# A change to a kernel

A Trainium2 kernel in raw Bass. Each change is traced through the code before it is run; then its result is given, and at the end why.

## The inputs

From the reference program:

~~~python
kernel_name = 'mk_vit_tower_cls_d1_tok_img256_r4_ca5121'
~~~

The reference program's inputs, by name, type and shape:

~~~text
x: float32 [128, 64, 64, 3]
cls_tok: float32 [1, 1, 64]
L0_tok_fc0_w: float32 [3, 32]
L0_tok_fc0_b: float32 [32]
L0_tok_sw0: float32 [32, 32, 20, 20]
L0_tok_cw0: float32 [32, 32]
L0_tok_cb0: float32 [32]
L0_tok_sw1: float32 [32, 32, 20, 20]
L0_tok_cw1: float32 [32, 32]
L0_tok_cb1: float32 [32]
L0_tok_sw2: float32 [32, 32, 20, 20]
L0_tok_cw2: float32 [32, 32]
L0_tok_cb2: float32 [32]
L0_tok_sw3: float32 [32, 32, 20, 20]
L0_tok_cw3: float32 [32, 32]
L0_tok_cb3: float32 [32]
L0_tok_fc1_w: float32 [32, 64]
L0_tok_fc1_b: float32 [64]
L0_tok_fc2_w: float32 [64, 1]
L0_tok_fc2_b: float32 [1]
L0_attn_in_w: float32 [64, 64]
L0_attn_in_b: float32 [64]
L0_attn_ln_g: float32 [64]
L0_attn_ln_b: float32 [64]
L0_attn_inproj_w: float32 [256, 64]
L0_attn_conv_w: float32 [128, 4]
L0_attn_conv_b: float32 [128]
L0_attn_xproj_w: float32 [48, 128]
L0_attn_dtproj_w: float32 [128, 16]
L0_attn_dtproj_b: float32 [128]
L0_attn_A_log: float32 [128, 16]
L0_attn_Dp: float32 [128]
L0_attn_outproj_w: float32 [64, 128]
L0_attn_out_w: float32 [64, 64]
L0_attn_out_b: float32 [64]
L0_attn_oln_g: float32 [64]
L0_attn_oln_b: float32 [64]
L0_ffn_gate_w: float32 [64, 16]
L0_ffn_gate_b: float32 [16]
L0_ffn_w1: float32 [16, 64, 128]
L0_ffn_b1: float32 [16, 128]
L0_ffn_w2: float32 [16, 128, 64]
L0_ffn_b2: float32 [16, 64]
L0_ffn_gamma: float32 [64]
L0_ffn_beta: float32 [64]
~~~

## The kernel

This version passes the check below. Parts that the changes do not touch are left out, as marked.

~~~python
import numpy as np
from contextlib import ExitStack
import concourse.bass as bass
from concourse import mybir
F32 = mybir.dt.float32
ACT = mybir.ActivationFunctionType
ALU = mybir.AluOpType
P = 128
B, H, W, CH, CIN = 128, 64, 64, 32, 3
M = 20
KR = 2 * M
CHUNK = 16
GI = 4
NG = CHUNK // GI
NCHUNK = B // CHUNK
LAYERS = 4
NB = 8
BC = 512
J = 4
KG = M // J
GX = NB * BC
DFT_N = 96
MIX_N = 2 * CHUNK
MIX_K = M // 2
FWD_C = [(0, 5), (5, 10), (10, 15), (15, 20), (20, 26), (26, CH)]
FC1 = 64
HALF = 64
def mixed_modes():
    order = []
    for slot in range(KG):
        for half in range(2):
            for j2 in range(2):
                if slot < KG - 1:
                    p, s = slot // 2, slot % 2
                    order.append(J * (2 * p + (s ^ half)) + 2 * s + j2)
                else:
                    order.append(J * slot + 2 * half + j2)
    return order
# ... lines 39 to 60 left out
def fno_program(nc, t, nchunk=NCHUNK):
    ctx = ExitStack()
    with ctx:
        def sb(name, shape):
            return ctx.enter_context(nc.sbuf_tensor(name, shape, F32))
        def sem(name):
            return ctx.enter_context(nc.semaphore(name))
# ... lines 68 to 79 left out
        fc1_bias = sb("fc1_bias", [P, 1])
        fc2_lhs = sb("fc2_lhs", [P, NB // 2, CH])
        fc2_bias = sb("fc2_bias", [P, 1])
        coords = sb("coords", [P, 2, NB // 2 * P])
        mix_w = sb("mix_w", [P, KG * M, HALF])
        S = sb("S", [P, 2, KG, CHUNK, HALF])
        D = sb("D", [P, CH, 2 * HALF])
        V = sb("V", [P, P, CH])
        x_T = sb("x_T", [P, CH, P])
        x_X = sb("x_X", [P, NG, GX])
        Y = sb("Y", [P, 2 * KR, CH])
# ... lines 91 to 94 left out
        ev = [ctx.enter_context(nc.psum_tensor(f"ev{i}", [P, BC], F32)) for i in range(4)]
        ga = [ctx.enter_context(nc.psum_tensor(f"ga{i}", [P, BC], F32)) for i in range(4)]
        N_EV, N_GA = len(ev), len(ga)
        cleared = sem("cleared")
        const_in = sem("const_in")
        bias_ready = sem("bias_ready")
        coords_in = [sem(f"coords_in{i}") for i in range(2)]
        mixw_in = sem("mixw_in")
        ev_ready = sem("ev_ready")
        ev_taken = sem("ev_taken")
        ga_ready = sem("ga_ready")
        ga_taken = sem("ga_taken")
        g1_used = sem("g1_used")
        wait_passed = sem("fno_wait_passed")
        pool_passed = sem("pool_passed")
        x_written = sem("x_written")
        xt_ready = sem("xt_ready")
        rows_ready = sem("rows_ready")
        stored = sem("stored")
        TURN_D, INV_T, TURN_X, FWD_W, FWD_H, MIX_T = 5, 8, 8, len(FWD_C), 2, KG * M // MIX_K
        TURN_V = TURN_S = TURN_X // 2
        INV_V = INV_S = INV_T // 2
        MIX_V = MIX_S = MIX_T // 2
        TURN_D0 = 3
        EV_FIRST = NG * (TURN_V + FWD_W + FWD_H)
        EV_MID = MIX_V + TURN_D0 + (NG - 1) * TURN_D + NG * (INV_V + TURN_V + FWD_W + FWD_H)
        EV_LAST = MIX_V + TURN_D0 + (NG - 1) * TURN_D + INV_V + (NG - 1) * INV_T + NG * (TURN_V + 1)
        EV_CHUNK = EV_FIRST + (LAYERS - 1) * EV_MID + EV_LAST
        GA_FIRST = NG * (NB + TURN_S)
        GA_MID = MIX_S + TURN_D - TURN_D0 + NG * (NB + TURN_S + INV_S)
        G1_T = 16
        GA_LAST = MIX_S + TURN_D - TURN_D0 + INV_S + NG * (NB + TURN_S + G1_T)
        GA_CHUNK = GA_FIRST + (LAYERS - 1) * GA_MID + GA_LAST
        XT_CHUNK = LAYERS * NG * NB
        def xt_done(kind, chunk, layer):
            return chunk * XT_CHUNK + (0 if kind == "first" else layer * (NG * NB) + NG * NB)
        def phases(eng, run):
            def chunk_phases(chunk):
                ev_c, ga_c = chunk * EV_CHUNK, chunk * GA_CHUNK
                run("first", chunk, ev_c, ga_c, None)
                with eng.Fori(0, LAYERS - 1) as layer:
                    run("mid", chunk, ev_c + layer * EV_MID + EV_FIRST, ga_c + layer * GA_MID + GA_FIRST, layer)
                run("last", chunk, ev_c + (EV_FIRST + (LAYERS - 1) * EV_MID), ga_c + (GA_FIRST + (LAYERS - 1) * GA_MID), LAYERS - 1)
            with eng.Fori(0, nchunk) as chunk:
                chunk_phases(chunk)
        zeroed = [fc0_rhs[:, :], inv_h[:, :], pw_all[:, :, :].rearrange("p a b -> p (a b)"),
                  fc2_lhs[:, :, :].rearrange("p a b -> p (a b)"),
                  mix_w[:, :, :].rearrange("p a b -> p (a b)"), D[:, :, :].rearrange("p a b -> p (a b)"),
                  S[:, :, :, :, :].rearrange("p a g b k -> p (a g b k)"), V[:, :, :].rearrange("p a b -> p (a b)"),
                  dc_bias[:, :, :].rearrange("p a b -> p (a b)")]
        block = ctx.enter_context(nc.Block())
        @block.gpsimd
        def _(pool):
            for tile in zeroed:
                pool.memset(tile, 0.0).then_inc(cleared, 1)
            pool.memset(coords[:, :, :].rearrange("p a n -> p (a n)"), 1.0).then_inc(cleared, 1)
            def run(kind, chunk, ev0, ga0, layer):
                if kind == "last":
                    return
                done = xt_done(kind, chunk, layer)
                for g in range(NG):
                    if kind == "first" and g:
                        pool.wait_ge(ev_ready, ev0 + (g - 1) * (TURN_V + FWD_W + FWD_H) + TURN_V + FWD_W)
                        pool.nop().then_inc(pool_passed, 1)
                    for i in range(NB):
                        bc, h0 = i % 2, 16 * (i // 2)
                        pool.wait_ge(x_written, done + NB * g + i + 1)
                        pool.nop().then_inc(pool_passed, 1)
                        blocks = x_X[:, g, 2 * BC * (i // 2):2 * BC * (i // 2) + 2 * BC]
                        pool.tensor_copy(x_T[:, :, H * bc + h0:H * bc + h0 + 16].rearrange("p c (s n) -> p c s n", n=2),
                                         blocks.rearrange("p (s a n c) -> p a c s n", s=8, a=2, n=2)[:, bc])\
                            .then_inc(xt_ready, 1)
            phases(pool, run)
        once = [(consts[:, :], t["dft"])]
        for b in range(2):
            once.append((inv_h[H * b:H * b + KR, H * b:H * b + H], t["dft"][0:KR, 3 * DFT_N:3 * DFT_N + H]))
            once.append((inv_w[W * b:W * b + KR, :], t["dft"][0:KR, 3 * DFT_N + P:3 * DFT_N + P + W]))
        for r in (0, HALF):
            for h in range(16):
                once.append((fc0_rhs[r + 3 * h:r + 3 * h + 3, CH * h:CH * h + CH], t["fc0_w"]))
            once.append((fc0_rhs[r + 48:r + 49, :].rearrange("p (h c) -> p h c", c=CH),
                         t["fc0_b"].rearrange("(a x c) -> a x c", a=1, x=1).to_broadcast([1, 16, CH])))
        for l in range(LAYERS):
            for q in range(J):
                n2 = q % 2
                once.append((pw_all[CH * q:CH * q + CH, l, CH * n2:CH * n2 + CH], t["cw"][l]))
            once.append((cb_raw[:, l:l + 1], t["cb"][l].rearrange("(c a) -> c a", a=1)))
        for q in range(J):
            once.append((fc1_w[CH * q:CH * q + CH, :], t["fc1_w"]))
        for q in range(2):
            once.append((fc1_bias[FC1 * q:FC1 * q + FC1, :], t["fc1_b"].rearrange("(f a) -> f a", a=1)))
            for i in range(NB // 2):
                once.append((fc2_lhs[FC1 * q:FC1 * q + FC1, i, 2 * i + q:2 * i + q + 1], t["fc2_w"]))
        once.append((fc2_bias[:, :], t["fc2_b"].rearrange("(a c) -> a c", a=1).to_broadcast([P, 1])))
        @block.sync
        def _(sp):
            sp.wait_ge(cleared, len(zeroed) + 1)
            sp.nop().then_inc(stored, 16)
            def load_coords(chunk, g):
                rows = t["coords"][bass.ds(chunk * NG + g, 1), :, :].rearrange("a p n -> (a p) n")
                for bc in range(2):
                    sp.dma_start(coords[HALF * bc:HALF * bc + 48, g % 2, :], rows[:, BC * bc:BC * bc + BC])\
                        .then_inc(coords_in[g % 2], 16)
            def load_mix(l):
                for j in range(J):
                    j2 = j % 2
                    sp.dma_start(mix_w[CH * j:CH * j + CH, :, CH * j2:CH * j2 + CH], t["sw"][l * J + j])\
                        .then_inc(mixw_in, 16)
            load_coords(0, 0)
            load_coords(0, 1)
            with nc.allow_non_contiguous_dma(reason="small weights, once"):
                for dst, src in once:
                    sp.dma_start(dst, src).then_inc(const_in, 16)
            load_mix(0)
            def chunk_loads(chunk, more):
                for g in range(2, NG):
                    sp.wait_ge(ga_taken, chunk * GA_CHUNK + (g - 2) * (NB + TURN_S) + NB + 1)
                    load_coords(chunk, g)
                if more:
                    for g in range(2):
                        sp.wait_ge(ga_taken, chunk * GA_CHUNK + (NG - 2 + g) * (NB + TURN_S) + NB + 1)
                        load_coords(chunk + 1, g)
                for l in range(1, LAYERS):
                    sp.wait_ge(ev_taken, chunk * EV_CHUNK + EV_FIRST + (l - 1) * EV_MID + MIX_V + 1)
                    load_mix(l)
                if more:
                    sp.wait_ge(ev_taken, chunk * EV_CHUNK + EV_FIRST + (LAYERS - 1) * EV_MID + MIX_V + 1)
                    load_mix(0)
                for g in range(NG):
                    sp.wait_ge(rows_ready, chunk * NG + g + 2)
                    rows = t["maps"][bass.ds(chunk * NG + g, 1), :, :].rearrange("a p n -> (a p n)")
                    rows = rows.rearrange("(b a i q n w) -> a n i q b w", b=2, a=2, i=NB, q=4, n=2)
                    for q in range(J):
                        sp.dma_start(rows[q // 2, q % 2], rows_out[CH * q:CH * q + NB, g, :]
                                     .rearrange("i (q b w) -> i q b w", q=4, b=2)).then_inc(stored, 16)
            if nchunk > 1:
                with sp.Fori(0, nchunk - 1) as chunk:
                    chunk_loads(chunk, True)
            chunk_loads(nchunk - 1, False)
            sp.wait_ge(stored, 16 * J * nchunk * NG + 16)
        @block.tensor
        def _(pe):
            pe.nop().then_inc(g1_used, 1)
            pe.wait_ge(const_in, 16 * len(once))
            pe.wait_ge(bias_ready, 1)
            def run(kind, chunk, ev0, ga0, layer):
                n = {"ev": 0, "ga": 0} if kind == "first" else {"ev": MIX_V, "ga": MIX_S}
                def ev_tile():
                    i = n["ev"]
                    pe.wait_ge(ev_taken, ev0 + max(i - N_EV + 1, 0) + 1)
                    n["ev"] += 1
                    return ev[i % N_EV]
                def ga_tile():
                    i = n["ga"]
                    pe.wait_ge(ga_taken, ga0 + max(i - N_GA + 1, 0) + 1)
                    n["ga"] += 1
                    return ga[i % N_GA]
                def ga_pair():
                    i = n["ga"]
                    pe.wait_ge(ga_taken, ga0 + max(i - N_GA + 2, 0) + 1)
                    n["ga"] += 2
                    passed()
                    return [ga[i % N_GA], ga[(i + 1) % N_GA]]
                def passed():
                    pe.nop().then_inc(wait_passed, 1)
                def mix_next():
                    nonlocal ev0, ga0
                    ev0, ga0 = (ev0 + EV_FIRST, ga0 + GA_FIRST) if kind == "first" else (ev0 + EV_MID, ga0 + GA_MID)
                    n["ev"] = n["ga"] = 0
                    to = 0 if kind == "first" else layer + 1
                    pe.wait_ge(mixw_in, (chunk * LAYERS + to + 1) * (16 * J))
                    def fifth(ps, k0, k, signal=None):
                        for jj in range(2):
                            h = slice(HALF * jj, HALF * jj + HALF)
                            last = pe.matmul(ps[h, MIX_N * k:MIX_N * k + MIX_N], mix_w[h, (KG - 1) * M + k0 + k, :],
                                             S[h, 0, KG - 1, :, 2 * (k0 + k):2 * (k0 + k) + 2], start=True, stop=True)
                        if signal is not None:
                            last.then_inc(signal, 1)
                    for p in range(2):
                        pairs = [(ev_tile(), ga_tile()) for _ in range(2)]
                        third = ev_tile() if p else ga_tile()
                        passed()
                        for a, pair in enumerate(pairs):
                            k0 = MIX_K * a
                            for k in range(MIX_K):
                                for jj, ps in enumerate(pair):
                                    row = slice(HALF * jj, HALF * jj + HALF)
                                    for cc in range(2):
                                        kg = 2 * p + (jj ^ cc)
                                        last = pe.matmul(ps[HALF * cc:HALF * cc + HALF, MIX_N * k:MIX_N * k + MIX_N],
                                                         mix_w[row, kg * M + k0 + k, :],
                                                         S[row, 0, kg, :, 2 * (k0 + k):2 * (k0 + k) + 2],
                                                         start=True, stop=True)
                                    if k == MIX_K - 1:
                                        last.then_inc(ga_ready if jj else ev_ready, 1)
                                if p == 0 and a == 0 and k == 0:
                                    pe.matmul(pair[0][:, 0:MIX_N], ident[0:CH, :], dc_bias[:, bass.ds(to, 1), :]
                                              .rearrange("p a b -> p (a b)"), start=False, stop=True,
                                              skip_group_check=True)
                                if k % 2:
                                    done = a == 1 and k == MIX_K - 1
                                    fifth(third, MIX_K * p, (MIX_K * a + k) // 2,
                                          (ev_ready if p else ga_ready) if done else None)
                def turn_d(g):
                    for i in range(TURN_D):
                        shared = g == 0 and i % 2
                        ps = ga_tile() if shared else ev_tile()
                        for s in range(4):
                            u = 4 * i + s
                            bc, r, kg = u // (2 * KG), (u // KG) % 2, u % KG
                            b0 = g * GI + 2 * bc
                            rows = S[:, r, kg, b0:b0 + 2, :].rearrange("p b k -> p (b k)")
                            last = pe.transpose(ps[:, P * s:P * s + P], rows, ident)
                        last.then_inc(ga_ready if shared else ev_ready, 1)
                    return n["ev"], n["ga"]
                def inverse_h(d_at, shared=True):
                    pe.wait_ge(ev_taken, ev0 + d_at[0] + 1)
                    pe.wait_ge(ga_taken, ga0 + d_at[1] + 1)
                    for i in range(INV_T):
                        ps = ga_tile() if shared and i % 2 else ev_tile()
                        for s in range(4):
                            last = pe.matmul(ps[0:HALF + KR, P * s:P * s + P], D[0:HALF + KR, 4 * i + s, 0:HALF + KR],
                                             inv_h[0:HALF + KR, :], start=True, stop=True)
                        last.then_inc(ga_ready if shared and i % 2 else ev_ready, 1)
                    return n["ev"], n["ga"]
                def inverse_h_pair(d_at, i):
                    pe.wait_ge(ev_taken, ev0 + d_at[0] + 1)
                    pe.wait_ge(ga_taken, ga0 + d_at[1] + 1)
                    pair = [ev_tile()]
                    passed()
                    pair.append(ga_tile())
                    passed()
                    for s in range(8):
                        for bp, ps in enumerate(pair):
                            r = HALF * bp
                            for bc, m in enumerate((HALF, KR)):
                                last = pe.matmul(ps[HALF * bc:HALF * bc + m, HALF * s:HALF * s + HALF],
                                                 D[r:r + KR, 8 * i + s, HALF * bc:HALF * bc + m],
                                                 inv_h[r:r + KR, r:r + HALF], start=True, stop=True)
                            if s == 7:
                                last.then_inc(ga_ready if bp else ev_ready, 1)
                    return n["ev"], n["ga"]
                def project_coords(g, part):
                    if part[0] == 0:
                        pe.wait_ge(coords_in[g % 2], (chunk * (NG // 2) + g // 2 + 1) * 32)
                    for i in part:
                        for bc, ps in enumerate(ga_pair()):
                            r = HALF * bc
                            pe.matmul(ps[:, :], coords[r:r + 49, g % 2, P * i:P * i + P], fc0_rhs[r:r + 49, :],
                                      start=True, stop=True).then_inc(ga_ready, 1)
                def inverse_w_and_pointwise(g, v_at, behind=None):
                    pe.wait_ge(ev_taken, ev0 + v_at[0] + 1)
                    pe.wait_ge(ga_taken, ga0 + v_at[1] + 1)
                    for i in range(NB // 2):
                        pair = ga_pair()
                        for bp in range(2):
                            for bc, ps in enumerate(pair):
                                r, n0 = HALF * bc, H * bp + 16 * i
                                pe.matmul(ps[HALF * bp:HALF * bp + HALF, :], inv_w[r:r + KR, :],
                                          V[r:r + KR, n0:n0 + 16, :].rearrange("p n c -> p (n c)"),
                                          start=True, stop=True)
                        for s in range(8):
                            for bc, ps in enumerate(pair):
                                r = HALF * bc
                                for bp in range(2):
                                    col = (8 * i + s) * P + HALF * bp
                                    last = pe.matmul(ps[HALF * bp:HALF * bp + HALF, HALF * s:HALF * s + HALF],
                                                     x_X[r:r + HALF, g, col:col + HALF], pw_rhs[r:r + HALF, :],
                                                     start=False, stop=True, skip_group_check=True)
                                if s == 7:
                                    last.then_inc(ga_ready, 1)
                        if i == 0 and behind is not None:
                            passed_on = behind()
                    return None if behind is None else passed_on
                def turn_x(g, part=range(TURN_X), written=None):
                    written = n["ga"] - NB if written is None else written
                    for i in part:
                        pe.wait_ge(ga_taken, ga0 + written + 2 * (i // 2) + 3)
                        passed()
                        ps = ga_tile() if i % 2 else ev_tile()
                        for q in range(4):
                            col = (4 * i + q) * P
                            last = pe.transpose(ps[:, P * q:P * q + P], x_X[:, g, col:col + P], ident)
                        last.then_inc(ga_ready if i % 2 else ev_ready, 1)
                    return n["ev"], n["ga"]
                def forward_w(g):
                    pe.wait_ge(xt_ready, xt_done(kind, chunk, layer) + NB * g + NB)
                    for c0, c1 in FWD_C:
                        ps = ev_tile()
# ... lines 384 to 390 left out
                        last.then_inc(ev_ready, 1)
                    return n["ev"]
                def forward_h(y_at):
                    pe.wait_ge(ev_taken, ev0 + y_at + 1)
                    for bp in range(2):
                        ps = ev_tile()
                        passed()
                        for kg in range(KG):
                            col = 2 * KR * kg
                            for r in range(2):
                                for jj in range(2):
                                    k0 = KR * bp + M * r + J * kg + 2 * jj
                                    last = pe.matmul(ps[HALF * jj:HALF * jj + HALF, col:col + 2 * KR],
                                                     Y[:, k0:k0 + 2, :].rearrange("p j c -> p (j c)"),
                                                     fwd_h[r][:, 0:2 * KR], start=r == 0, stop=r == 1)
                        last.then_inc(ev_ready, 1)
                def last_group(g, v_at, behind):
                    inverse_w_and_pointwise(g, v_at, behind)
                    written = n["ga"] - NB
                    gelu_at, x_at = [], []
                    def fc1(i):
                        pe.wait_ge(ev_taken, ev0 + x_at[i // 2][0] - TURN_V // 2 + i % 2 + 2)
                        pe.wait_ge(ga_taken, ga0 + x_at[i // 2][1] - TURN_S // 2 + i % 2 + 2)
                        passed()
                        for q in range(J):
                            ps = ga_tile()
                            passed()
                            r = CH * q
                            for half in range(2):
                                col = BC * (2 * i + half)
                                last = pe.matmul(ps[FC1 * half:FC1 * half + FC1, :], fc1_w[r:r + CH, :],
                                                 x_X[r:r + CH, g, col:col + BC], start=True, stop=True)
                            last.then_inc(ga_ready, 1)
                        gelu_at.append(n["ga"])
                    def fc2(i):
                        pe.wait_ge(ga_taken, ga0 + gelu_at[i] + 1)
                        passed()
                        for q in range(J):
                            last = pe.matmul(fc2_ps[CH * q:CH * q + CH, :], fc2_lhs[:, i, :],
                                             g1[:, (J * i + q) % N_G1, :], start=i == 0, stop=i == NB // 2 - 1)
                        last.then_inc(g1_used if i < NB // 2 - 1 else ev_ready, 1)
                    x_at.append(turn_x(g, range(TURN_X // 2), written))
                    fc1(0)
                    x_at.append(turn_x(g, range(TURN_X // 2, TURN_X), written))
                    v_next = None
                    if g + 1 < NG:
                        d_at = turn_d(g + 1)
                        fc1(1)
                        v_next = inverse_h(d_at, shared=False)
                    else:
                        fc1(1)
                    fc2_ps = ev_tile()
                    passed()
                    fc2(0)
                    fc1(2)
                    fc2(1)
                    fc1(3)
                    fc2(2)
                    return v_next, lambda: fc2(3)
                v_at = None
                if kind != "first":
                    pe.wait_ge(ev_taken, ev0 + MIX_V + 1)
                    pe.wait_ge(ga_taken, ga0 + MIX_S + 1)
                    passed()
                    v_at = inverse_h(turn_d(0))
                if kind == "first":
                    project_coords(0, range(NB // 2))
                if kind == "last":
                    behind = None
                    for g in range(NG):
                        v_at, behind = last_group(g, v_at, behind)
                    behind()
                    return
                for g in range(NG):
                    if kind != "first" and g + 1 < NG:
                        d_at = inverse_w_and_pointwise(g, v_at, lambda: turn_d(g + 1))
                        written = n["ga"] - NB
                        for i in range(INV_T // 2):
                            turn_x(g, range(2 * i, 2 * i + 2), written)
                            if i < INV_T // 2 - 1:
                                inverse_h_pair(d_at, i)
                        y_at = forward_w(g)
                        v_at = inverse_h_pair(d_at, INV_T // 2 - 1)
                        forward_h(y_at)
                        continue
                    if kind != "first":
                        inverse_w_and_pointwise(g, v_at)
                    turn_x(g)
                    ahead = kind == "first" and g + 1 < NG
                    if ahead:
                        project_coords(g + 1, range(NB // 4))
                    y_at = forward_w(g)
                    if ahead:
                        project_coords(g + 1, range(NB // 4, NB // 2))
                    forward_h(y_at)
                mix_next()
            phases(pe, run)
        @block.vector
        def _(dve):
            dve.wait_ge(const_in, 16 * len(once))
            for l in range(LAYERS):
                last = dve.tensor_scalar(dc_bias[:, l, 0:2 * CHUNK:2], cb_raw[:, l:l + 1].to_broadcast([CH, CHUNK]),
                                         64.0, None, ALU.mult)
            last.then_inc(bias_ready, 1)
            dve.nop().then_inc(ev_taken, 1)
            dve.nop().then_inc(rows_ready, 1)
            def run(kind, chunk, ev0, ga0, layer):
                n = {"ev": 0}
                def ev_tile():
                    i = n["ev"]
                    dve.wait_ge(ev_ready, ev0 + i + 1)
                    n["ev"] += 1
                    return ev[i % N_EV]
                def take(dst, src):
                    dve.tensor_copy(dst, src).then_inc(ev_taken, 1)
                def mix():
                    for i, (kg, k0) in enumerate([(0, 0), (0, MIX_K), (2, 0), (2, MIX_K), (KG - 1, MIX_K)]):
                        ps = ev_tile()
                        if i < MIX_V - 1:
                            dve.wait_ge(ga_ready, ga0 + i + i // 2 + 1)
                        if i == 0:
                            dve.tensor_copy(pw_rhs[:, :], pw_all[:, bass.ds(layer, 1), :].rearrange("p a n -> p (a n)"))
                        z = ps[:, 0:MIX_K * MIX_N].rearrange("p (k b r) -> p b k r", k=MIX_K, r=2)
                        s = S[:, :, kg, :, 2 * k0:2 * (k0 + MIX_K)].rearrange("p s b (k r) -> p s b k r", r=2)
                        dve.tensor_scalar(s[:, 1, :, :, 1], z[:, :, :, 0], -1.0, None, ALU.mult)
                        dve.tensor_copy(s[:, 1, :, :, 0], z[:, :, :, 1])
                        take(s[:, 0], z)
                def turn_d(step=1):
                    for i in range(0, TURN_D, step):
                        bank = ev_tile()[:, :]
                        u = 4 * i
                        if u == 2 * KG - 2:
                            d = D[:, :, J * u:J * u + HALF].rearrange("p c (b k) -> p c b k", b=2)[:, :, :, 0:8]
                            take(d, bank.rearrange("p (b k c) -> p c b k", b=2, c=CH))
                        else:
                            k0 = HALF * (u // (2 * KG)) + J * (u % (2 * KG))
                            take(D[:, :, k0:k0 + 16], bank.rearrange("p (k c) -> p c k", c=CH))
                def inverse_h(step=2):
                    for i in range(0, INV_T, step):
                        take(V[0:HALF + KR, :, 4 * i:4 * i + 4],
                             ev_tile()[0:HALF + KR, :].rearrange("p (c n) -> p n c", n=P))
                def inverse_h_pair(i):
                    take(V[0:HALF + KR, 0:HALF, 8 * i:8 * i + 8],
                         ev_tile()[0:HALF + KR, :].rearrange("p (c n) -> p n c", n=HALF))
                def turn_x(g, part=range(0, TURN_X, 2)):
                    for i in part:
                        if kind != "last":
                            dve.wait_ge(xt_ready, xt_done(kind, chunk, layer) + NB * g + 2 * (i // 2) + 2)
                        take(x_X[:, g, BC * i:BC * i + BC], ev_tile()[:, :])
                def forward_w():
                    for c0, c1 in FWD_C:
                        take(Y[:, :, c0:c1],
                             ev_tile()[:, 0:2 * KR * (c1 - c0)].rearrange("p (c k) -> p k c", k=2 * KR))
                def forward_h(g):
                    for bp in range(2):
                        b0 = g * GI + bp
                        take(S[:, 0, :, b0:b0 + 3:2, 0:KR],
                             ev_tile()[:, 0:2 * KG * KR].rearrange("p (g b k) -> p g b k", b=2, g=KG))
                def maps(g):
                    dve.tensor_scalar(rows_out[:, g, :], ev_tile()[:, :], fc2_bias[:, :], None, ALU.add)\
                        .then_inc(ev_taken, 1)
                    dve.wait_ge(ev_taken, ev0 + n["ev"] + 1)
                    dve.nop().then_inc(rows_ready, 1)
                if kind != "first":
                    mix()
                    turn_d(2)
# ... lines 557 to 559 left out
                for g in range(NG):
                    if kind == "mid" and g + 1 < NG:
                        turn_d()
                        for i in range(INV_T // 2):
# ... lines 564 to 570 left out
                    turn_x(g)
                    more = kind == "last" and g + 1 < NG
                    if more:
                        turn_d()
# ... lines 575 to 580 left out
                    if kind == "last":
                        maps(g)
            phases(dve, run)
        @block.scalar
        def _(act):
            act.wait_ge(const_in, 16 * len(once))
            act.nop().then_inc(ga_taken, 1)
            def run(kind, chunk, ev0, ga0, layer):
                n = 0
                def inverse_h():
                    m = n
                    for i in range(1, INV_T, 2):
                        act.wait_ge(ga_ready, ga0 + m + 1)
                        act.activation(V[0:HALF + KR, :, 4 * i:4 * i + 4],
                                       ga[m % N_GA][0:HALF + KR, :].rearrange("p (c n) -> p n c", n=P), ACT.Copy)\
                            .then_inc(ga_taken, 1)
                        m += 1
                    return m
                if kind != "first":
                    for kg, k0 in [(1, 0), (1, MIX_K), (KG - 1, 0), (3, 0), (3, MIX_K)]:
                        act.wait_ge(ga_ready, ga0 + n + 1)
                        if kg < KG - 1:
                            act.wait_ge(ev_ready, ev0 + kg // 2 * 2 + k0 // MIX_K + 1)
                        z = ga[n % N_GA][:, 0:MIX_K * MIX_N].rearrange("p (k b r) -> p b k r", k=MIX_K, r=2)
                        s = S[:, :, kg, :, 2 * k0:2 * (k0 + MIX_K)].rearrange("p s b (k r) -> p s b k r", r=2)
                        act.activation(s[:, 1, :, :, 1], z[:, :, :, 0], ACT.Copy, scale=-1.0)
                        act.activation(s[:, 1, :, :, 0], z[:, :, :, 1], ACT.Copy)
                        act.activation(s[:, 0], z, ACT.Copy).then_inc(ga_taken, 1)
                        n += 1
                    for i in range(1, TURN_D, 2):
                        act.wait_ge(ga_ready, ga0 + n + 1)
                        k0 = HALF * (4 * i // (2 * KG)) + J * (4 * i % (2 * KG))
                        act.activation(D[:, :, k0:k0 + 16], ga[n % N_GA][:, :].rearrange("p (k c) -> p c k", c=CH),
                                       ACT.Copy).then_inc(ga_taken, 1)
                        n += 1
                    n = inverse_h()
                for g in range(NG):
                    for i in range(NB):
                        act.wait_ge(ga_ready, ga0 + n - i + 2 * (i // 2) + 2)
                        f = ACT.Copy if kind == "first" else ACT.Gelu
                        bc, h0 = i % 2, 16 * (i // 2)
                        blocks = x_X[:, g, 2 * BC * (i // 2):2 * BC * (i // 2) + 2 * BC]
                        x_new = act.activation(blocks.rearrange("p (s a n) -> p s a n", s=8, a=2)[:, :, bc, :],
                                               ga[n % N_GA][:, :].rearrange("p (s n) -> p s n", s=8), f)
                        x_new.then_inc(ga_taken, 1)
                        if kind != "last":
                            act.wait_ge(ga_taken, ga0 + n + 2)
                            act.nop().then_inc(x_written, 1)
                        n += 1
                    def turn_x(i):
                        if kind != "last":
                            act.wait_ge(xt_ready, xt_done(kind, chunk, layer) + NB * g + 2 * (i // 2) + 2)
                        act.wait_ge(ga_ready, ga0 + n + 1)
                        act.activation(x_X[:, g, BC * i:BC * i + BC], ga[n % N_GA][:, :], ACT.Copy)\
                            .then_inc(ga_taken, 1)
                        return n + 1
                    def fc1(i):
                        for m in range(J * i, J * i + J):
                            act.wait_ge(ga_ready, ga0 + n + m - J * i + 1)
                            if i == 1:
                                act.wait_ge(rows_ready, chunk * NG + g + 1)
                            else:
                                act.wait_ge(g1_used, chunk * (NG * (J - 1)) + (J - 1) * g + max(i - 1, 0) + 1)
                            act.activation(g1[:, m % N_G1, :], ga[(n + m - J * i) % N_GA][:, :], ACT.Gelu,
                                           bias=fc1_bias[:, :]).then_inc(ga_taken, 1)
                        return n + J
                    def inverse_h_pair(i):
                        act.wait_ge(ga_ready, ga0 + n + 1)
                        act.activation(V[0:HALF + KR, HALF:P, 8 * i:8 * i + 8],
                                       ga[n % N_GA][0:HALF + KR, :].rearrange("p (c n) -> p n c", n=HALF), ACT.Copy)\
                            .then_inc(ga_taken, 1)
                        return n + 1
                    for i in range(1, TURN_X, 2):
                        n = turn_x(i)
                        if kind == "mid" and g + 1 < NG:
                            n = inverse_h_pair(i // 2)
                        if kind == "last" and i == TURN_X // 2 - 1:
                            n = fc1(0)
                    if kind == "last":
                        for i in range(1, J):
                            n = fc1(i)
            phases(act, run)
DM, DI, DS, DTR, DC, WS = 64, 128, 16, 16, 4, 32
SEQ = H + 1
BLK = 2048
HB = BLK // 2
NBLK = B * H // BLK
TAIL = B
NTOK = B * SEQ
NE, FF = 16, 128
EPS = 1e-5
BF16 = mybir.dt.bfloat16
U32 = mybir.dt.uint32
def token_program(nc, t):
    ctx = ExitStack()
    with ctx:
        def sb(name, shape, dt=F32):
            return ctx.enter_context(nc.sbuf_tensor(name, shape, dt))
        padded = []
        table = {}
        def sem(name, per_block=0):
            table[name] = (ctx.enter_context(nc.semaphore(name)), per_block)
            return name
        loads = []
        def load(name, shape, src):
            tile = sb(name, shape)
            loads.append((tile, src))
            return tile
        def twice(name, cols, src):
            tile = sb(name, [P, cols])
            for hf in range(2):
                loads.append((tile[DM * hf:DM * hf + DM, :], src))
            return tile
        def diagonal(name, rows, cols, src):
            tile = sb(name, [2 * rows, 2 * cols])
            padded.append(tile[:, :])
            for hf in range(2):
                loads.append((tile[rows * hf:rows * hf + rows, cols * hf:cols * hf + cols], src))
            return tile
        def column(name, n, src):
            return load(name, [n, 1], src.rearrange("(p a) -> p a", a=1))
        def columns(name, src):
            return twice(name, 1, src.rearrange("(p a) -> p a", a=1))
# ... lines 704 to 721 left out
        A = load("A", [DI, DS], t["A_log"])
# ... lines 723 to 738 left out
        NT = HB // P
# ... lines 740 to 766 left out
        psA = ctx.enter_context(nc.psum_tensor("psA", [P, BLK], F32))
        psB = ctx.enter_context(nc.psum_tensor("psB", [P, BLK], F32))
        N_ZERO = 4 + len(padded)
        NS_ALL = 2 * DS
        NC = HB // BC
        NM = NC * NE
# ... lines 773 to 827 left out
        CHAIN = 35
        block = ctx.enter_context(nc.Block())
        def blocks(eng, body):
            with eng.Fori(0, NBLK) as blk:
                body(blk, BLK, WS)
            body(NBLK, TAIL, 1)
        def stand_alone(eng):
            eng.nop().then_inc(S_(wait_passed), 1)
        def counters(eng, blk):
            seen, before = {}, {}
            def base(per):
                if per not in before:
                    before[per] = blk * per if isinstance(blk, int) else eng.snap(blk * per)
                return before[per]
            def wait(name, k=None, unit=1):
                s, per = table[name]
                k = seen.get(name, 0) + 1 if k is None else k
                seen[name] = k
                eng.wait_ge(s, base(per * unit) + k * unit)
            wait.base = base
            return wait
        def S_(name):
            return table[name][0]
        def cut(w):
            return [(c, min(BC, w - c)) for c in range(0, w, BC)]
        def both(tile, w, c=0, n=None, rows=slice(None)):
            return tile[rows, :].rearrange("p (h n) -> p h n", h=2)[:, :, c:c + (w // 2 if n is None else n)]
        def paired(ps, c, n):
            return ps[:, 2 * c:2 * c + 2 * BC].rearrange("p (h n) -> p h n", h=2)[:, :, 0:n]
        def scans(w):
            return 2 if w == BLK else 1
        def piece(tile, w, s, rows=slice(None)):
            return tile[rows, HB * s:HB * s + HB] if w == BLK else both(tile, w, rows=rows)
        def flat(tile, w, c0=0):
            if w == BLK:
                return tile[:, c0:c0 + HB]
            return tile[:, c0:c0 + w].rearrange("p (h n) -> p h n", h=2)
        @block.gpsimd
        def _(pool):
            pool.memset(eps[:, :], EPS).then_inc(S_(zeroed), 1)
            for d in decay:
                pool.memset(d[:, :], 0.0).then_inc(S_(zeroed), 1)
            for tile in padded:
                pool.memset(tile, 0.0).then_inc(S_(zeroed), 1)
            pool.memset(sel[:, :, :].rearrange("p a b -> p (a b)"), 0.0).then_inc(S_(zeroed), 1)
        @block.sync
        def _(sp):
            sp.wait_ge(S_(zeroed), N_ZERO)
            with nc.allow_non_contiguous_dma(reason="small weights, once"):
                for dst, src in loads:
                    sp.dma_start(dst[tuple(slice(None) for _ in dst.shape)], src).then_inc(S_(weights_in), 16)
                sp.dma_start(gate_b[:, :], t["gate_b"].rearrange("(a e) -> a e", a=1).to_broadcast([P, NE]))\
                    .then_inc(S_(weights_in), 16)
            sp.nop().then_inc(S_(stored), 16)
            gpb = B // GI // NBLK
            def load_raw(blk):
                src = t["maps"][bass.ds(blk * gpb, gpb), :, :].rearrange("g p n -> (g p n)")
                for hf in range(2):
                    sp.dma_start(raw[:, :, DM * hf:DM * hf + DM],
                                 src.rearrange("(h j n w) -> h n j w", h=2, n=P, w=W)[hf]).then_inc(S_(maps_in), 16)
            def store(blk):
                sp.wait_ge(S_(out_ready), blk + 2)
                for hf in range(2):
                    sp.dma_start(t["out"][:, bass.ds(blk * BLK + hf * HB, HB)], out_t[DM * hf:DM * hf + DM, :])\
                        .then_inc(S_(stored), 16)
            load_raw(0)
            with sp.Fori(0, NBLK - 1) as blk:
                sp.wait_ge(S_(raw_free), blk * NC + NC)
                load_raw(blk + 1)
                store(blk)
            store(NBLK - 1)
            sp.wait_ge(S_(out_ready), NBLK + 2)
            tail = t["out"][:, B * H:NTOK].rearrange("d (k h i) -> h d k i", k=NBLK, h=2)
            for hf in range(2):
                sp.dma_start(tail[hf], out_t[DM * hf:DM * hf + DM, 0:TAIL // 2].rearrange("p (k i) -> p k i", k=NBLK))\
                    .then_inc(S_(stored), 16)
            sp.wait_ge(S_(stored), 16 * (2 * (NBLK + 1) + 1))
        @block.tensor
        def _(pe):
# ... lines 907 to 911 left out
            def body(blk, w, win):
# ... lines 913 to 916 left out
                def packed(ps, lhs, rhs, c, n):
                    return pe.matmul(ps[:, c:c + n], lhs[:, :], rhs[:, c:c + n], start=True, stop=True)
# ... lines 919 to 999 left out
                for s in range(scans(w)):
                    def spread_c(n, i):
                        for hf in range(2):
                            which = s if w == BLK else hf
                            at, m = (BC * hf, BC) if w == BLK else (hw * hf, hw)
                            c = BC * hf if w == BLK else 0
                            last = pe.matmul(slots[i % 3][:, at:at + m], sel[0:96, DS * which + n, :], parts[:, c:c + m],
                                             start=True, stop=True)
                        last.then_inc(S_(bc_ready), 1)
                    def turn_b(n, i):
                        wait(b_scaled, DS * s + n + 1)
                        stand_alone(pe)
                        for j in range(ws // P if w == BLK else 2):
                            m = P if w == BLK else hw
                            last = pe.transpose(slots[i % 3][:, m * j:m * j + m], b_du[n % 2][0:m, j, :],
                                                ident[0:m, 0:m])
                        last.then_inc(S_(bc_ready), 1)
                    def feed(n, which):
                        i = 2 * (DS * s + n) + which
                        if i >= 3:
                            wait(hc_ready if (i - 3) % 2 else scanned, (i - 3) // 2 + 1)
                        (spread_c if which else turn_b)(n, i)
                    def add_y(n):
                        wait(hc_ready, DS * s + n + 1)
                        if s and n == 0:
                            wait(yz_ready, s)
                        for c, m in cut(ws):
                            last = pe.matmul(psA[:, c:c + m], ident[:, :], hc[n % 2][:, c:c + m],
                                             start=n == 0, stop=n == DS - 1)
                        last.then_inc(S_(y_added), 1)
# ... lines 1030 to 1052 left out
                last.then_inc(S_(gl_ready), 1)
                def first(e, c, n):
                    for hf in range(2):
                        r = slice(DM * hf, DM * hf + DM)
                        at = HB + BC * hf
                        last = pe.matmul(psA[:, at:at + n], w1[r, FF * e:FF * e + FF], xn[r, c:c + n],
                                         start=True, stop=True)
                    last.then_inc(S_(hid_ready), 1)
                def gates(i, e, c, n):
                    for hf in range(2):
                        at = HB * (i % 2) + BC * hf
                        last = pe.matmul(psB[:, at:at + n], sel[0:96, NE * hf + e, :], parts[:, c:c + n],
                                         start=True, stop=True)
                    last.then_inc(S_(g_ready), 1)
                def second(i, e, c, n):
                    wait(gated, i + 1)
                    stand_alone(pe)
                    for hf in range(2):
                        last = pe.matmul(psA[DM * hf:DM * hf + DM, c:c + n], w2[:, e, :], hid_g[i % 2][:, hf, 0:n],
                                         start=False, stop=True, skip_group_check=True)
                    last.then_inc(S_(hid_used), 1)
                steps = [(e, c, n) for c, n in cuts for e in range(NE)]
                stand_alone(pe)
                first(*steps[0])
                wait(gate_ready)
                for j in range(nt):
# ... lines 1079 to 1082 left out
                for i, (e, c, n) in enumerate(steps):
                    if i:
                        wait(relu_ready, i)
                        stand_alone(pe)
                        first(e, c, n)
                    if i >= 2:
                        wait(gated, i - 1)
# ... lines 1090 to 1109 left out
                def layernorm():
                    for c, n in cuts:
                        wait(centered)
                        act.activation(sq[:, c:c + n], psA[:, c:c + n], ACT.Square).then_inc(S_(squared), 1)
                    for c, n in cuts:
                        j, m = 2 * c // P, 2 * max(n // P, 1)
                        wait(variance)
                        act.activation(std[0:tp, j:j + m], psB[0:tp, c:c + m], ACT.Sqrt, bias=eps[0:tp, :])\
                            .then_inc(S_(std_ready), 1)
                    for c, n in cuts:
                        act.activation(cen[:, c:c + n], psA[:, c:c + n], ACT.Copy).then_inc(S_(cen_ready), 1)
# ... lines 1121 to 1180 left out
        def _(dve):
# ... lines 1182 to 1191 left out
            dve.tensor_scalar(A[:, :], A[:, :], -1.0, None, ALU.mult).then_inc(S_(consts_ready), 1)
            dve.nop().then_inc(S_(out_ready), 1)
            def body(blk, w, win):
                wait = counters(dve, blk)
# ... lines 1196 to 1199 left out
                def mark(ins):
                    n_link[0] += 1
                    ins.then_inc(S_(chain), 1)
                    return n_link[0]
                def after(k):
                    dve.wait_ge(S_(chain), wait.base(CHAIN) + k)
                def link(ins):
                    after(mark(ins))
# ... lines 1208 to 1233 left out
                def split(src):
                    c = slice(0, hw)
                    link(dve.tensor_copy(parts[0:32, c], src))
                    link(dve.tensor_tensor(rest[:, c], src, parts[0:32, c], ALU.subtract))
                    link(dve.tensor_copy(part2[:, c], rest[:, c]))
                    dve.tensor_copy(parts[32:64, c], part2[:, c])
                    dve.tensor_tensor(parts[64:96, c], rest[:, c], part2[:, c], ALU.subtract).then_inc(S_(parts_ready), 1)
# ... lines 1241 to 1290 left out
                for s in range(scans(w)):
# ... lines 1292 to 1311 left out
                    last_scan = s == scans(w) - 1
                    if w == BLK and last_scan:
                        marks = []
                        for c, n in cuts:
# ... lines 1316 to 1384 left out
def lay_out(x):
    f = {k: np.ascontiguousarray(v) for k, v in x.items()}
    c = f["x"].reshape(B // GI, 2, 2, H // 16, 16, W, CIN)
    c = c.transpose(0, 4, 6, 2, 3, 1, 5).reshape(B // GI, 16 * CIN, NB * P)
    sw = np.stack([f[f"L0_tok_sw{i}"] for i in range(LAYERS)])
    sw = sw.reshape(LAYERS, CH, CH, M, KG, J).transpose(0, 5, 1, 4, 3, 2).reshape(LAYERS * J, CH, KG * M, CH)
    out = {
# ... lines 1392 to 1398 left out
        "iota": np.tile(np.arange(NE, dtype=np.float32), (P, 1)),
# ... lines 1400 to 1411 left out
def declare(nc, arrays):
    return {k: nc.dram_tensor(f"in_{k}", v.shape, mybir.dt.from_np(v.dtype), kind="ExternalInput").ap()
            for k, v in arrays.items()}
def kernel(**inputs):
# ... lines 1416 to 1420 left out
    t["maps"] = nc.dram_tensor("maps", (B // GI, P, P), F32).ap()
    t["out"] = nc.dram_tensor("out", (DM, NTOK), F32, kind="ExternalOutput").ap()
# ... lines 1423 to 1431 left out
~~~

## The check

Each version is built for the chip and then run in the instruction-level simulator with its race detector on. The run must end, and the outputs must be finite and agree with the reference within bounds. A version can fail by a data race, a semaphore race, a deadlock, NaN or inf, wrong values, a read of memory that it has not written, or a refusal by the build. The simulator fills memory that was never written with NaN and refuses most reads of bytes that still belong to an earlier tile.

## Change 1, to the kernel above

~~~diff
--- before.py
+++ after.py
@@ -153,6 +153,9 @@
                     return
                 done = xt_done(kind, chunk, layer)
                 for g in range(NG):
+                    if kind == "first" and g == 0:
+                        pool.wait_ge(rows_ready, chunk * NG + 1)
+                        pool.nop().then_inc(pool_passed, 1)
                     if kind == "first" and g:
                         pool.wait_ge(ev_ready, ev0 + (g - 1) * (TURN_V + FWD_W + FWD_H) + TURN_V + FWD_W)
                         pool.nop().then_inc(pool_passed, 1)
@@ -231,6 +234,9 @@
                 with sp.Fori(0, nchunk - 1) as chunk:
                     chunk_loads(chunk, True)
             chunk_loads(nchunk - 1, False)
+            sp.wait_ge(ga_taken, (nchunk - 1) * GA_CHUNK + (NG - 2) * (NB + TURN_S) + NB + 1)
+            load_coords(0, 0)
+            sp.wait_ge(coords_in[0], (nchunk * (NG // 2) + 1) * 32)
             sp.wait_ge(stored, 16 * J * nchunk * NG + 16)
         @block.tensor
         def _(pe):
@@ -238,7 +244,9 @@
             pe.wait_ge(const_in, 16 * len(once))
             pe.wait_ge(bias_ready, 1)
             def run(kind, chunk, ev0, ga0, layer):
-                n = {"ev": 0, "ga": 0} if kind == "first" else {"ev": MIX_V, "ga": MIX_S}
+                n = {"ev": MIX_V, "ga": MIX_S}
+                if kind != "mid" and kind != "last":
+                    n = {"ev": 0, "ga": 0 if kind == "lead" else NB // 2}
                 def ev_tile():
                     i = n["ev"]
                     pe.wait_ge(ev_taken, ev0 + max(i - N_EV + 1, 0) + 1)
@@ -334,9 +342,9 @@
                             if s == 7:
                                 last.then_inc(ga_ready if bp else ev_ready, 1)
                     return n["ev"], n["ga"]
-                def project_coords(g, part):
+                def project_coords(g, part, ahead=0):
                     if part[0] == 0:
-                        pe.wait_ge(coords_in[g % 2], (chunk * (NG // 2) + g // 2 + 1) * 32)
+                        pe.wait_ge(coords_in[g % 2], ((chunk + ahead) * (NG // 2) + g // 2 + 1) * 32)
                     for i in part:
                         for bc, ps in enumerate(ga_pair()):
                             r = HALF * bc
@@ -448,17 +456,21 @@
                     fc2(2)
                     return v_next, lambda: fc2(3)
                 v_at = None
+                if kind == "lead":
+                    project_coords(0, range(NB // 4))
+                    return
                 if kind != "first":
                     pe.wait_ge(ev_taken, ev0 + MIX_V + 1)
                     pe.wait_ge(ga_taken, ga0 + MIX_S + 1)
                     passed()
                     v_at = inverse_h(turn_d(0))
                 if kind == "first":
-                    project_coords(0, range(NB // 2))
+                    project_coords(0, range(NB // 4, NB // 2))
                 if kind == "last":
                     behind = None
                     for g in range(NG):
                         v_at, behind = last_group(g, v_at, behind)
+                    project_coords(0, range(NB // 4), ahead=1)
                     behind()
                     return
                 for g in range(NG):
@@ -484,6 +496,7 @@
                         project_coords(g + 1, range(NB // 4, NB // 2))
                     forward_h(y_at)
                 mix_next()
+            run("lead", 0, 0, 0, None)
             phases(pe, run)
         @block.vector
         def _(dve):
~~~

### Trace

1. Hunks in order.
   - Pool: in "first" at g == 0, a wait on `rows_ready` and a `pool_passed` nop.
   - SP tail: a wait on `ga_taken`, an extra `load_coords(0, 0)` into `coords[.., 0, :]` on `coords_in[0]`, and a wait on it.
   - PE `n`: "lead" starts at ga 0, "first" at ga 4.
   - `project_coords`: an `ahead` term in the coords wait.
   - PE body: "lead" projects two pairs, "first" only the last two pairs, and "last" projects two pairs for the next chunk before `behind()`, into `ga` banks.
   - PE calls `run("lead", 0, 0, 0, None)` before `phases`.

2. Constants. KG = 5, MIX_K = 10, MIX_T = 10, MIX_S = 5, TURN_S = 4, INV_S = 4. GA_FIRST = 4·12 = 48. GA_MID = 5 + 2 + 4·16 = 71. GA_LAST = 5 + 2 + 4 + 4·28 = 123. GA_CHUNK = 48 + 213 + 123 = 384. NG//2 = 2, so each `coords_in[i]` gets two loads per chunk, 64 counts.

3. Pool hunk. DVE starts `rows_ready` at 1 and adds one per map. The pool waits for chunk·4 + 1, which is 1 in chunk 0 and 5 in chunk 1: all maps of the previous chunk are written. PE issues the last group's fc2(3) without needing the pool in that phase, so this wait does not close a cycle. Before pool overwrites `x_T`, of which `g1` is a view, the wait for the last map puts it behind the `fc2` reads; the readers in `forward_w` are long past. The wait is followed by its nop on `pool_passed`, as its neighbour is. It closes.

4. Lead. `n["ga"]` = 0, ga0 = 0. `ga_pair` at i = 0 and i = 2 waits for `ga_taken` ≥ 1, which ACT's nop supplies after the constants. Banks 0,1 and then 2,3 are written. `coords_in[0]` ≥ 32 comes from `load_coords(0, 0)`. "first" in chunk 0 then starts at i = 4: it waits for ga0 + 3 and writes banks 0,1; at i = 6 it waits for ga0 + 5 and writes banks 2,3. ACT reads `ga[n % N_GA]` from n = 0: banks 0, 1, 2, 3, and so on. Chunk 0 is consistent.

5. Ahead projection in "last", PE's count. `n["ga"]` starts at MIX_S = 5. `turn_d(0)` takes 2 (i = 1, 3), giving 7. Shared `inverse_h` takes 4, giving 11. Each `last_group` takes 8 in `inverse_w_and_pointwise`, 4 in `turn_x` and 16 in `fc1`; the inner `turn_d(g + 1)` and `inverse_h(.., shared=False)` use ev only. 11 + 4·28 = 123, which agrees with GA_LAST.

6. Do the banks match the reader's? `ga_pair` returns `[ga[i % N_GA], ga[(i + 1) % N_GA]]`. At i = 123 that is banks 3 and 0; at i = 125 it is banks 1 and 2. The semaphore numbers line up, since ga0 + 123 is the next ga0', but the bank numbers do not. `n` is not reset as `mix_next` resets it. ACT's `run` has `n = 0` in the next "first", so it reads banks 0, 1, 2, 3. The tile for bc = 0, i = 0 lies in bank 3 while ACT takes bank 0.

7. Is the overwrite itself gated? At i = 123 the wait is `ga_taken` ≥ ga0 + 122, so tiles through 120 are taken, freeing bank 3 (tile 119) and bank 0 (tile 120). At i = 125 the wait is ga0 + 124, so tiles through 122 are taken. Against earlier tiles there is no conflict.

8. Against ACT's new reads. ACT at n = 0 waits for `ga_ready` ≥ ga0' + 2, when the first pair has finished, and reads bank 0. At n = 1 the wait is `ga0 + n - i + 2 * (i // 2) + 2`, again ga0' + 2, and it reads bank 1. PE's third ahead tile writes bank 1, gated only by `ga_taken` ≥ ga0' + 1, which ACT supplied with the last gelu of the previous chunk. Its completion makes `ga_ready` ga0' + 3, which ACT does not wait for. Nothing puts this write before or after ACT's read of bank 1. In time they also lie close: PE starts bank 1 right after the first pair, while ACT spends one 512-column activation on bank 0 and then reads bank 1. The Trainium skill's PSUM page states that TensorE and ScalarE on the same bank and quadrant at once is a PSUM collision, and that it is not arbitrated. This is met at the turn from chunk 0 to chunk 1.

9. Even if the read fell cleanly on one side, bank 0 holds the bc = 1 product instead of bc = 0, so the values would be wrong as well.

10. Loads for the ahead projection, middle chunk. In chunk 0 the wait is ((0 + 1)·2 + 0 + 1)·32 = 96. Loads of g = 0, g = 2 and the next chunk's g = 0 give 96; SP issues the third after `ga_taken` of the first phase. No block there. The buffer's next overwrite, g = 2, waits for `ga_taken` ≥ chunk·384 + 9, after all eight tiles of group 0. It closes.

11. Last chunk, 7. The PE wait is ((7 + 1)·2 + 1)·32 = 544. Eight chunks give 16 loads, 512 counts. The 17th load stands after `chunk_loads(nchunk - 1, False)`. That call ends with `sp.wait_ge(rows_ready, chunk * NG + g + 2)`, for g = 3 the value 33. `rows_ready` reaches 33 only with the 32nd map, which needs fc2(3) from `behind()`. PE issues `behind()` after `project_coords(0, .., ahead=1)`. SP waits for PE and PE waits for SP: a cycle, certain on every schedule, but met only at the end of the eighth chunk.

12. Operand legality: the ahead matmuls use the shapes and operands of the former ones. The accumulation group of `fc2_ps` remains open in an ev bank, while the ahead tiles go to `ga` banks, so its written bits are not disturbed.

13. Two structural faults stand: the unordered write and read of `ga[1]` at the first chunk boundary, and the end-of-run cycle in chunk 7. The race comes seven chunks earlier and does not depend on an unseen line, so a detector running with the simulation should report it first. Wrong values would follow from the same bank shift. The deadlock is the main alternative, if the race is not reported before the stop. The forecast is a failure by a data race on a PSUM bank.

Verdict before the run: it fails with a data race (chance of passing: 2 in 100).

### Result

The version failed with a data race.

~~~text
PsumBankConflict: PSUM bank conflict (core 0): Activation READ(ga1) and the earlier PE WRITE(ga1) both use PSUM bank 5, partitions 0-31, and nothing orders them: the earlier instruction is PE instruction #7331 and engine Activation is only synchronized with PE instructions through #7330.
Prior Instruction I-6277 :  PE Matmult out=[dt.float32@ga1_set:[[512, 128], [1, 512]]] in=[dt.float32@fc0_rhs_set:[[512, 49], [1, 512]], dt.float32@coords_set+128:[[1024, 49], [1, 128]]] start_tensor_calc=True stop_tensor_calc=True tile_size=(64, 128) tile_position=(0, 0)  update:S[ga_ready]++1
Current Instruction I-7337 : ACT Activation wait:S[ga_ready]>=R[Activation_tmp_7330] out=[dt.float32@x_X_set+64:[[16384, 128], [128, 8], [1, 64]]] in=[dt.float32@ga1_set:[[512, 128], [1, 512]], 0, 1, 0] func=ActivationFunctionType.Copy  update:S[ga_taken]++1
~~~

## Trying a fix

Steps 6 and 8 name this fault: PE instruction #7331 is the third ahead tile, n 125, in `ga1`; Activation, synchronized through #7330, reads its own tile 1 there. Banks must restart at 0 while `fc2(3)` keeps the old `ga0`. Step 11's cycle needs the tail load moved.

~~~diff
--- before.py
+++ after.py
@@ -218,4 +218,7 @@
                         sp.wait_ge(ga_taken, chunk * GA_CHUNK + (NG - 2 + g) * (NB + TURN_S) + NB + 1)
                         load_coords(chunk + 1, g)
+                else:
+                    sp.wait_ge(ga_taken, chunk * GA_CHUNK + (NG - 2) * (NB + TURN_S) + NB + 1)
+                    load_coords(0, 0)
                 for l in range(1, LAYERS):
                     sp.wait_ge(ev_taken, chunk * EV_CHUNK + EV_FIRST + (l - 1) * EV_MID + MIX_V + 1)
@@ -235,6 +238,4 @@
                     chunk_loads(chunk, True)
             chunk_loads(nchunk - 1, False)
-            sp.wait_ge(ga_taken, (nchunk - 1) * GA_CHUNK + (NG - 2) * (NB + TURN_S) + NB + 1)
-            load_coords(0, 0)
             sp.wait_ge(coords_in[0], (nchunk * (NG // 2) + 1) * 32)
             sp.wait_ge(stored, 16 * J * nchunk * NG + 16)
@@ -471,5 +472,8 @@
                     for g in range(NG):
                         v_at, behind = last_group(g, v_at, behind)
+                    ga_last = ga0
+                    ga0, n["ga"] = ga0 + GA_LAST, 0
                     project_coords(0, range(NB // 4), ahead=1)
+                    ga0 = ga_last
                     behind()
                     return
~~~

The ahead pairs now use banks 0, 1 and 2, 3 after `ga_taken` reaches ga0 + 124, so all 123 tiles are taken. ACT's last gelus need no `fc2(3)`, hence no cycle. Restoring `ga0` keeps the wait of `behind()`. The 17th coords load now precedes the waits for rows, with its reader wait kept. The remaining risk is an ordering at a later chunk boundary or in left-out lines that the first race hid. Chance of passing: 85 in 100.

The patched version passed the check.

The run confirms that the patched version orders and computes correctly in the simulator; it was not run on a chip. The patch cures the fault and keeps the ahead projection before `behind()`. Its first pair waits for ga0 + 124, one tile more than banks 0 and 1 need, which is ga0 + 123. The moved coords load was not run alone, so that hunk is not proven necessary by a run.

## Why change 1 failed

The deciding rule is the code's own: PE and ACT must derive the same bank from the same tile count, and a semaphore value that lines up does not make the banks line up. Before the change each phase's tiles were produced within PE's own count for it, which `mix_next` or a new `run` restarted where ACT restarts.

A chip would be harmed too. The Trainium skill's PSUM page gives an error and mostly wrong data for a TensorE write beside a ScalarE read of one bank and quadrant, and a clean miss still reads the wrong tile.

The trace in hindsight. Steps 6 and 8 decided it: 123 mod 4 is 3, and ACT waits only for ga0' + 2 before reading bank 1. The recount holds: `GA_LAST` 123, `GA_CHUNK` 384, ahead gates ga0 + 122 and ga0 + 124 in the failing version, coords waits 96 and 544.

The first result settles the race on `ga1`. The cycle of step 11 was not run: `rows_ready` 33 needs the 32nd map from `behind()`, while PE waits for a 17th load that SP issues later. The code supports it. The patched version removes it by issuing that load before the waits for rows, so `behind()` can stay last. Step 3 leans on `forward_w`, partly left out, for the `x_T` readers.

To carry over. When tiles of a later phase are produced early, check that the producer's bank index, and not only its semaphore value, restarts where the consumer's does; here a phase length of 123 is not a multiple of the four banks. Also check that the early work does not wait for a load queued behind a result that the same engine has yet to issue.
